# A change to a kernel

A Trainium2 kernel in raw Bass. Each change is traced through the code before it is run; then its result is given, and at the end why.

## The inputs

The reference program's inputs, by name, type and shape:

~~~text
L0_attn_x: float32 [2, 1024, 512]
L0_attn_wq: float32 [512, 512]
L0_attn_bq: float32 [512]
L0_attn_wk: float32 [512, 512]
L0_attn_bk: float32 [512]
L0_attn_wv: float32 [512, 512]
L0_attn_bv: float32 [512]
L0_attn_wo: float32 [512, 512]
L0_attn_bo: float32 [512]
L0_ffn_W_router: float32 [512, 8]
L0_ffn_W_gate: float32 [512, 1376]
L0_ffn_W_up: float32 [512, 1376]
L0_ffn_W_down: float32 [1376, 512]
L0_ffn_sA_gate: float32 [512, 8]
L0_ffn_sB_gate: float32 [8, 1376]
L0_ffn_sA_up: float32 [512, 8]
L0_ffn_sB_up: float32 [8, 1376]
L0_ffn_sA_down: float32 [1376, 8]
L0_ffn_sB_down: float32 [8, 512]
L0_ffn_A_gate: float32 [8, 512, 8]
L0_ffn_B_gate: float32 [8, 8, 1376]
L0_ffn_A_up: float32 [8, 512, 8]
L0_ffn_B_up: float32 [8, 8, 1376]
L0_ffn_A_down: float32 [8, 1376, 8]
L0_ffn_B_down: float32 [8, 8, 512]
L0_ffn_expert_bias: float32 [8]
~~~

## The kernel

This version passes the check below. Parts that the changes do not touch are left out, as marked.

~~~python
import math
from contextlib import ExitStack
import concourse.bass as bass
from concourse import mybir
ALU = mybir.AluOpType
ACT = mybir.ActivationFunctionType
AXX = mybir.AxisListType.X
F32 = mybir.dt.float32
F32R = mybir.dt.float32r
P = 128
BATCH, SEQ, D = 2, 1024, 512
TOK = BATCH * SEQ
KD = D // P
TILES = TOK // P
TB = SEQ // P
GT = 4
GN = GT * P
GROUPS = TOK // GN
GB = GROUPS // BATCH
HEADS, DK = 16, 32
E, R = 8, 8
TOP_K = 2
ER = E * R
DFF = 1376
FC = -(-DFF // P)
NZ = 2 * ER + 2 * R + E
AUG = P + 1
UPW = 2 * KD * P
UPB = 2 * 2 * P
UPC = UPW + UPB
DNC = D + ER + R
SH = ER
SL = ER + R
SH2 = 96
EPS_LN, EPS = 1e-5, 1e-8
RSCALE = 1.0 / R
ROUTE_STEPS = 10
INPUTS = {
# ... lines 39 to 43 left out
def program(nc, dram, out, scr_hi, scr_lo, scr_z, scr_att):
    ctx = ExitStack()
    with ctx:
        def sem(name):
            return ctx.enter_context(nc.semaphore(name))
        def sb(name, shape, dt=F32):
            return ctx.enter_context(nc.sbuf_tensor(name, shape, dt))
        ident = sb("ident_sb", [P, P])
        wtok = sb("wtok", [P, TILES, E])
        bdn = sb("bdn", [P, 2, D], F32R)
        up_raw = sb("up_raw", [P, FC, UPC])
        dn_raw = sb("dn_raw", [P, FC, DNC])
        kvacc = sb("kvacc", [P, BATCH, KD, AUG])
        bo_b = sb("bo_b", [P, D])
        bv_b = sb("bv_b", [P, D])
        bq_c = sb("bq_c", [P, KD])
        nbq = sb("nbq", [P, KD])
        base = -(-nc.sbuf_base // 32) * 32
        place = [base]
        def at(name, shape, dt=F32):
            size = 4 * math.prod(shape[1:])
            t = nc.alloc_sbuf_tensor_at(name, shape, dt, offset=place[0])
            place[0] += -(-size // 32) * 32
            assert place[0] <= nc.sbuf_usable_end, (name, place[0])
            return t
        x3_h = at("x3_h", [P, KD, GN], F32R)
        x3_l = at("x3_l", [P, KD, GN], F32R)
        m_h = at("m_h", [P, BATCH, KD, D], F32R)
        wq_at = place[0]
        wq_h = at("wq_h", [P, KD, D], F32R)
        wq_l = at("wq_l", [P, KD, D], F32R)
        qrelu = at("qrelu", [P, GN])
        qexp = at("qexp", [P, 2, GN])
        den = qexp[:, 0, :]
        m_l_at = place[0]
        m_l = at("m_l", [P, BATCH, KD, D], F32R)
        ksel = at("ksel", [P, BATCH, KD, HEADS])
        hrow = at("hrow", [P, KD, P], F32R)
        qf_at = place[0]
# ... lines 83 to 85 left out
        end_at = place[0]
        kcur = at("kcur", [P, KD, HEADS])
        rr = at("rr", [P, GN], F32R)
        x3r = at("x3r", [P, 2, D])
        place[0] = qf_at
        kvm = at("kvm", [P, KD, P])
        kvt_h = at("kvt_h", [P, KD, P], F32R)
        kvt_l = at("kvt_l", [P, KD, P], F32R)
        wo_h = at("wo_h", [P, KD, D], F32R)
        wo_l = at("wo_l", [P, KD, D], F32R)
        assert place[0] <= end_at - 4 * 4 * P
        place[0] = m_l_at
        w_raw = at("w_raw", [P, 2, KD, D])
        raw_end = place[0]
        place[0] = end_at
        hmask = at("hmask", [P, P])
        hcol = at("hcol", [P, KD, HEADS])
        hrow_raw = at("hrow_raw", [P, KD, P])
        bdn_raw = at("bdn_raw", [P, 2, D])
        place[0] = base
        wk_h = at("wk_h", [P, KD, D], F32R)
        wk_l = at("wk_l", [P, KD, D], F32R)
        wv_h = at("wv_h", [P, KD, D], F32R)
# ... lines 109 to 115 left out
        xn = at("xn", [P, D])
        assert place[0] <= m_l_at
        place[0] = raw_end
        xin = at("xin", [P, 2, D])
        kb = at("kb", [P, D])
        krelu = at("krelu", [P, D])
        kexp = at("kexp", [P, D])
        kf = at("kf", [P, 2, D])
        vf = at("vf", [P, 2, KD, AUG])
        stats = at("stats", [P, 6])
# ... lines 126 to 143 left out
        zf = at("zf", [P, 2, ER])
        zs = at("zs", [P, 2, R])
        zst = at("zst", [P, 2, 2, P], F32R)
        assert place[0] <= end_at - 4 * 4 * P
        place[0] = end_at - 4 * 4 * P
        zt = at("zt", [P, 2 * 2, P], F32R)
        assert place[0] <= end_at, (place[0], end_at)
        place[0] = base
# ... lines 152 to 169 left out
        bank = [ctx.enter_context(nc.psum_tensor(f"bank{i}", [P, 512], F32)) for i in range(2)]
        pair = ctx.enter_context(nc.psum_tensor("bank23", [P, 2, 512], F32))
        bank += [pair[:, 0, :], pair[:, 1, :]]
        bank += [ctx.enter_context(nc.psum_tensor(f"bank{i}", [P, 512], F32)) for i in range(4, 8)]
        ps_xt, ps_k, ps_kv, ps_v, ps_z, ps_zt = bank[0], bank[1], pair, bank[4], bank[5], bank[6]
        ps_q, ps_den, ps_exp, ps_att = [bank[0], bank[1]], bank[2], [bank[4], bank[5]], [bank[6], bank[7]]
        ps_out, ps_zd, ps_g, ps_u, ps_t = bank[0:4], bank[4], bank[5], bank[6], bank[7]
        consts_in = sem("consts_in")
# ... lines 178 to 195 left out
        k_ready = sem("k_ready")
        kb_done = sem("kb_done")
# ... lines 198 to 200 left out
        vf_done = sem("vf_done")
        z_ready = sem("z_ready")
# ... lines 203 to 207 left out
        kv_ready = sem("kv_ready")
        kvacc_done = sem("kvacc_done")
        zt_ready = sem("zt_ready")
        zt_done = sem("zt_done")
        scr_x = [sem("scr_x_even"), sem("scr_x_odd")]
# ... lines 213 to 220 left out
        act1 = sem("act1")
        pool1 = sem("pool1")
        s2_in = sem("s2_in")
        up_in = sem("up_in")
        dn_in = sem("dn_in")
        kvm_done = sem("kvm_done")
        kvt_ready = sem("kvt_ready")
        kvt_h_done = sem("kvt_h_done")
        kvt_l_done = sem("kvt_l_done")
        m_ready = sem("m_ready")
        m_h_done = sem("m_h_done")
        m_l_done = sem("m_l_done")
        w2_h = sem("w2_h")
        w2_l = sem("w2_l")
        x3_in = sem("x3_in")
# ... lines 236 to 238 left out
        qexp_done = sem("qexp_done")
        q_done = sem("q_done")
# ... lines 241 to 247 left out
        qnh_done = sem("qnh_done")
        qnl_done = sem("qnl_done")
        att_ready = sem("att_ready")
        x3r_in = [sem("x3r_even"), sem("x3r_odd")]
        xbo_done = sem("xbo_done")
        att_done = sem("att_done")
        att_out = sem("att_out")
# ... lines 255 to 277 left out
        kvb_done = sem("kvb_done")
        bdn_done = sem("bdn_done")
        out_done = sem("out_done")
        def wait(eng, s, value):
            if not isinstance(value, int) or value > 0:
                eng.wait_ge(s, value)
        def tiles(eng, body):
            body(0, 0, 0)
            with eng.Fori(0, TILES // 2 - 2) as p:
                body(2 * p + 1, p, 1)
                body(2 * p + 2, p + 1, 0)
            for t in range(TILES - 3, TILES):
                body(t, t // 2, t % 2)
        def ahead(t, n):
            return not isinstance(t, int) or t + n < TILES
        block = ctx.enter_context(nc.Block())
        @block.sync
        def _(sp):
            def load_x(t, s):
                sp.dma_start(xin[:, s, :], dram["x"][bass.ds(t * P, P), :]).then_inc(xin_done[s], 16)
            load_x(0, 0)
            load_x(1, 1)
            sp.dma_start(ident[:], dram["ident"]).then_inc(ident_in, 16)
            sp.dma_start(w_raw[:, 0], dram["wkT"]).then_inc(wk_in, 16)
            sp.dma_start(w_raw[:, 1], dram["wvT"]).then_inc(wv_in, 16)
            sp.dma_start(a_raw[:], dram["a_all"]).then_inc(a_in, 16)
            sp.wait_ge(ln_done, 1)
            load_x(2, 0)
            def x3_load(g):
                sp.dma_start(x3_h[:].bitcast(F32), scr_hi[:, :, bass.ds(g * GN, GN)]).then_inc(x3_in, 16)
                sp.dma_start(x3_l[:].bitcast(F32), scr_lo[:, :, bass.ds(g * GN, GN)]).then_inc(x3_in, 16)
            def store_z(t):
                sp.wait_ge(zt_done, t + 1)
                sp.dma_start(scr_z[:, :, bass.ds(t * P, P)], zt[:].bitcast(F32)).then_inc(scr_zd, 16)
            def stage1(t, s, more=True):
                if more:
                    sp.wait_ge(ln_done, t + 2)
                    load_x(t + 3, 1 - s)
                sp.wait_ge(xtl, t + 1)
                sp.dma_start(scr_hi[:, :, bass.ds(t * P, P)], xt_h[:, s].bitcast(F32)).then_inc(scr_x[s], 16)
                sp.dma_start(scr_lo[:, :, bass.ds(t * P, P)], xt_l[:, s].bitcast(F32)).then_inc(scr_x[s], 16)
# ... lines 319 to 321 left out
            sp.wait_ge(wset_l, 2)
            sp.dma_start(w_raw[:, 0], dram["woT"]).then_inc(s2_in, 16)
            sp.dma_start(w_raw[:, 1], dram["wqT"]).then_inc(s2_in, 16)
            def load_ffn(c):
                sp.dma_start(up_raw[:, bass.ds(c, 1)], dram["ffn_up"][:, bass.ds(c, 1)]).then_inc(up_in, 16)
                sp.dma_start(dn_raw[:, bass.ds(c, 1)], dram["ffn_dn"][:, bass.ds(c, 1)]).then_inc(dn_in, 16)
            with sp.Fori(0, TILES // 2 - 2) as p:
                stage1(2 * p + 1, 1)
# ... lines 330 to 335 left out
            stage1(TILES - 2, 0, more=False)
            store_z(TILES - 3)
            stage1(TILES - 1, 1, more=False)
            sp.wait_ge(z_ready, TILES)
            for s in range(2):
                sp.wait_ge(scr_x[s], 32 * TILES // 2)
            x3_load(0)
            store_z(TILES - 2)
            store_z(TILES - 1)
            def x4_load(g):
                for i, src in enumerate((scr_hi, scr_lo)):
                    sp.dma_start(x4[:, bass.ds(g % 2, 1), i].rearrange("p o k n -> p (o k) n").bitcast(F32),
                                 src[:, :, bass.ds(g * GN, GN)]).then_inc(x4_in, 16)
            def x3r_load(t, s):
                sp.dma_start(x3r[:, s, :], dram["x"][bass.ds(t * P, P), :]).then_inc(x3r_in[s], 16)
            def att_store(g, more):
                for j in range(GT):
                    t = g * GT + j
                    sp.wait_ge(att_done, t + 1)
                    sp.dma_start(scr_att[bass.ds(t * P, P), :], x3r[:, j % 2, :]).then_inc(att_out, 16)
                    sp.wait_ge(att_out, 16 * (t + 1))
                    if more or j + 2 < GT:
                        x3r_load(t + 2, j % 2)
            sp.wait_ge(bdn_done, 1)
            sp.wait_ge(m_l_done, BATCH * KD)
            x3r_load(0, 0)
            x3r_load(1, 1)
            sp.wait_ge(q_ready, KD)
            x3_load(1)
            early = TILES // 2 - 2
            for c in range(early, FC - GROUPS + 2):
                load_ffn(c)
            with sp.Fori(0, GROUPS - 2) as g:
                sp.wait_ge(q_ready, KD * (g + 2))
# ... lines 370 to 376 left out
            def z4_load(g):
                sp.dma_start(z4[:].bitcast(F32), scr_z[:, :, bass.ds(g * GN, GN)]).then_inc(z4_in, 16)
            def res_load(g):
                sp.dma_start(res[:], scr_att[bass.ds(g * GN, GN), :].rearrange("(j p) n -> p j n", p=P)).then_inc(res_in, 16)
            def store(g):
                for j in range(GT):
# ... lines 383 to 398 left out
        def _(pool):
# ... lines 400 to 422 left out
            def route(t):
# ... lines 424 to 439 left out
                tt(wtok[:, bass.ds(t, 1), :].rearrange("p o e -> p (o e)"), sel[:], ssum[:, 0:1].to_broadcast([P, E]),
                   ALU.mult).then_inc(route_done, 1)
            rstd_of(0)
            rstd_of(1)
# ... lines 444 to 448 left out
            def key_sums(g):
                wait(pool, den_ready, g)
                nc.gpsimd.tensor_copy(kcur[:], ksel[:, bass.ds(g // GB, 1)].rearrange("p o k n -> p (o k) n")
                                      ).then_inc(kcur_done, 1)
            def residual(g):
                for j in range(GT):
                    pool.wait_ge(x3r_in[j % 2], 16 * (2 * g + j // 2 + 1))
                    nc.gpsimd.tensor_tensor(x3r[:, j % 2, :], x3r[:, j % 2, :], bo_b[:], ALU.add).then_inc(xbo_done, 1)
            pool.wait_ge(bdn_done, 1)
            pool.wait_ge(m_l_done, BATCH * KD)
            key_sums(0)
            with pool.Fori(1, GROUPS) as g:
                key_sums(g)
                residual(g - 1)
            residual(GROUPS - 1)
        @block.scalar
        def _(act):
            def round_to(dst, src):
                return nc.scalar.activation(dst, src, ACT.Copy)
            def shared_cols(st):
                return st[:, :, 1, SH:].rearrange("p a (b c) -> p a b c", c=32)[:, :, :, 0:R]
            def tokens_hi(t, s, uses):
                act.wait_ge(xt_ready, t + 1)
                wait(act, scr_x[s], 32 * uses)
                round_to(xt_h[:, s].rearrange("p k n -> p (k n)"), ps_xt[:]).then_inc(xth, 1)
            def lora_hi(t):
                act.wait_ge(zf_done, t + 1)
                round_to(zst[:, :, :, 0:ER], zf[:].unsqueeze(2).to_broadcast([P, 2, 2, ER]))
                round_to(shared_cols(zst), zs[:].unsqueeze(2).to_broadcast([P, 2, 2, R])).then_inc(zhi_done, 1)
            def lora_out(t):
                act.wait_ge(zt_ready, t + 1)
                act.wait_ge(scr_zd, 16 * (t + 1))
                round_to(zt[:].rearrange("p k n -> p (k n)"), ps_zt[:]).then_inc(zt_done, 1)
            def stage1(t, half, s):
                act.wait_ge(kb_done, t + 1)
                nc.scalar.activation(krelu[:], kb[:], ACT.Relu, scale=-1.0).then_inc(act1, 1)
                act.wait_ge(act1, t + 1)
                wait(act, kf_done, t)
                nc.scalar.activation(kexp[:], krelu[:], ACT.Exp, scale=-1.0).then_inc(kexp_done, 1)
                if ahead(t, 1):
                    tokens_hi(t + 1, 1 - s, half + s)
                act.wait_ge(v_ready, t + 1)
                round_to(vf[:, s, :, 0:P], ps_v[:].rearrange("p (k n) -> p k n", n=P)).then_inc(vf_done, 1)
                if not (isinstance(t, int) and t == 0):
                    lora_hi(t - 1)
                act.wait_ge(zraw_done, t + 1)
                nc.scalar.activation(rexp[:], zraw[:, NZ - E:], ACT.Exp, scale=-1.0).then_inc(rexp_done, 1)
                if not (isinstance(t, int) and t == 0):
                    lora_out(t - 1)
            act.sem_inc(scr_zd, 16)
            tokens_hi(0, 0, 0)
            act.wait_ge(wk_in, 16)
            round_to(wk_h[:], w_raw[:, 0]).then_inc(wset_h, 1)
            act.wait_ge(wv_in, 16)
            round_to(wv_h[:], w_raw[:, 1]).then_inc(wset_h, 1)
            act.wait_ge(a_in, 16)
            round_to(a_h[:], a_raw[:]).then_inc(wset_h, 1)
            act.wait_ge(cleared, 1)
            tiles(act, stage1)
            lora_hi(TILES - 1)
            lora_out(TILES - 1)
            act.wait_ge(s2_in, 96)
            act.wait_ge(kv_ready, TILES)
            act.wait_ge(kvm_done, 1)
            round_to(wo_h[:], w_raw[:, 0]).then_inc(w2_h, 1)
            for b in range(BATCH):
                act.wait_ge(kvt_ready, b + 1)
                wait(act, m_ready, b * KD)
                round_to(kvt_h[:].rearrange("p k n -> p (k n)"), ps_zt[:]).then_inc(kvt_h_done, 1)
                if b == 0:
                    round_to(wq_h[:], w_raw[:, 1]).then_inc(w2_h, 1)
                for c in range(KD):
                    act.wait_ge(m_ready, b * KD + c + 1)
                    round_to(m_h[:, b, c], [ps_k, ps_v][c % 2][:]).then_inc(m_h_done, 1)
            round_to(hrow[:], hrow_raw[:]).then_inc(w2_h, 1)
            round_to(bdn[:], bdn_raw[:]).then_inc(w2_h, 1)
            def queries(g):
                for c in range(KD):
                    n = g * KD + c
                    act.wait_ge(q_ready, n + 1)
                    wait(act, qexp_done, n)
                    nc.scalar.activation(qrelu[:], ps_q[c % 2][:], ACT.Relu, scale=-1.0,
                                         bias=nbq[:, c:c + 1]).then_inc(qrelu_done, 1)
                    act.wait_ge(qrelu_done, n + 1)
                    wait(act, q_done, n - 1)
                    nc.scalar.activation(qexp[:, c % 2, :], qrelu[:], ACT.Exp, scale=-1.0).then_inc(qexp_done, 1)
            def normalised(g):
                act.wait_ge(rden_done, g + 1)
                round_to(rr[0:HEADS, :], den[0:HEADS, :]).then_inc(rr_h, 1)
                wait(act, att_ready, g * GT)
                for c in range(KD):
                    act.wait_ge(qn_done, g * KD + c + 1)
                    round_to(qn_h[:, c, :], qf[:, c, :]).then_inc(qnh_done, 1)
            act.wait_ge(m_l_done, BATCH * KD)
            act.wait_ge(rr_clear, 1)
            queries(0)
            normalised(0)
# ... lines 546 to 548 left out
            def split_up(c, s, through):
                act.wait_ge(u_ready, through + 1)
                round_to(up_h[:, s, :], up_raw[:, bass.ds(c, 1), :].rearrange("p o n -> p (o n)")).then_inc(uph_done, 1)
            def split_dn(c, s, through):
                act.wait_ge(d_done, through + 1)
                round_to(dn_h[:, s, :], dn_raw[:, bass.ds(c, 1), :].rearrange("p o n -> p (o n)")).then_inc(dnh_done, 1)
            def chunk(n, c, s, first=False, last=False, before=None):
                if not last:
                    split_up(c + 1, 1 - s, n)
# ... lines 558 to 604 left out
        def _(dve):
            def sub(dst, a, b):
                return nc.vector.tensor_tensor(dst, a, b.bitcast(F32), ALU.subtract)
            def clear():
                nc.vector.memset(kvacc[:], 0.0).then_inc(kvacc_done, 1)
                nc.vector.memset(zst[:].bitcast(F32), 0.0)
                nc.vector.memset(vf[:, :, :, P:AUG], 1.0).then_inc(cleared, 1)
                dve.wait_ge(cleared, 1)
# ... lines 613 to 628 left out
            def key_values(t, pair):
                dve.wait_ge(kv_ready, t + 1)
                acc = kvacc[:, bass.ds(pair // (TB // 2), 1)].rearrange("p o (a b) n -> p (o a) (b n)", b=2)
                nc.vector.tensor_tensor(acc, acc, ps_kv[:, :, 0:2 * AUG], ALU.add).then_inc(kvacc_done, 1)
                dve.wait_ge(kvacc_done, pair + 2)
# ... lines 634 to 636 left out
            def compare(t):
                dve.wait_ge(rden1_done, t + 1)
                nc.vector.reciprocal(score[:], rden1[:]).then_inc(score_done, 1)
                dve.wait_ge(score_done, 2 * t + 1)
                nc.vector.tensor_tensor(biased[:], score[:], eb_b[:], ALU.add).then_inc(score_done, 1)
                dve.wait_ge(score_done, 2 * t + 2)
                other = biased[:].unsqueeze(1).to_broadcast([P, E, E])
                own = biased[:].unsqueeze(2).to_broadcast([P, E, E])
                nc.vector.tensor_tensor(gt[:], other, own, ALU.is_gt)
                nc.vector.tensor_tensor(eq[:], other, own, ALU.is_equal).then_inc(ahead_done, 1)
            def select(t):
                dve.wait_ge(rank_done, t + 1)
                nc.vector.scalar_tensor_tensor(sel[:], rank[:], float(TOP_K), score[:], ALU.is_lt, ALU.mult
                                               ).then_inc(sel_done, 1)
            def lora_weighted(t):
                dve.wait_ge(route_done, t + 1)
                nc.vector.tensor_scalar(zs[:], zraw[:, 2 * ER:2 * ER + 2 * R].rearrange("p (a r) -> p a r", a=2),
                                        RSCALE, None, ALU.mult)
                weight = wtok[:, bass.ds(t, 1), :].unsqueeze(3).to_broadcast([P, 1, E, R])
                for a in range(2):
                    last = nc.vector.tensor_tensor(
                        zf[:, a:a + 1].rearrange("p a (e r) -> p a e r", e=E),
                        zraw[:, a * ER:(a + 1) * ER].rearrange("p (a e r) -> p a e r", a=1, e=E), weight, ALU.mult)
                last.then_inc(zf_done, 1)
            def lora_lo(t):
                dve.wait_ge(zf_done, t + 1)
                dve.wait_ge(zhi_done, t + 1)
                stack_lo(zst, zf, zs).then_inc(zst_done, 1)
            def stage1(t, half, s):
                first = isinstance(t, int) and t == 0
                if not first:
                    compare(t - 1)
                    select(t - 1)
                dve.wait_ge(k_ready, t + 1)
                nc.vector.tensor_tensor(kb[:], ps_k[:], bk_b[:], ALU.add).then_inc(kb_done, 1)
                if ahead(t, 2):
                    stats_of(t + 2, s, half + 1)
                dve.wait_ge(kexp_done, t + 1)
                nc.vector.scalar_tensor_tensor(kf[:, s, :], kb[:], 0.0, kexp[:], ALU.max, ALU.add).then_inc(kf_done, 1)
                if ahead(t, 1):
                    tokens_lo(t + 1, 1 - s)
                if not first:
                    lora_weighted(t - 1)
                if ahead(t, 2):
                    normalise(t + 2, s)
                if not first:
                    lora_lo(t - 1)
                dve.wait_ge(z_ready, t + 1)
                nc.vector.tensor_copy(zraw[:], ps_z[:, 0:NZ]).then_inc(zraw_done, 1)
                if s == 0 and not first:
                    key_values(t - 1, half - 1)
# ... lines 688 to 692 left out
            dve.wait_ge(wset_h, 1)
            sub(wk_l[:], w_raw[:, 0], wk_h[:]).then_inc(wset_l, 1)
            dve.wait_ge(wset_h, 2)
            sub(wv_l[:], w_raw[:, 1], wv_h[:]).then_inc(wset_l, 1)
            dve.wait_ge(wset_h, 3)
            sub(a_l[:], a_raw[:], a_h[:]).then_inc(wset_l, 1)
            clear()
            dve.wait_ge(consts_in, 96)
            tiles(dve, stage1)
            compare(TILES - 1)
            select(TILES - 1)
            lora_weighted(TILES - 1)
            lora_lo(TILES - 1)
            key_values(TILES - 1, TILES // 2 - 1)
            dve.wait_ge(s2_in, 96)
            nc.vector.tensor_scalar(nbq[:], bq_c[:], -1.0, None, ALU.mult)
            for b in range(BATCH):
                wait(dve, kvt_ready, b)
                for c in range(KD):
                    nc.vector.scalar_tensor_tensor(kvm[:, c, :], bv_b[:, c * P:(c + 1) * P], kvacc[:, b, c, P:AUG],
                                                   kvacc[:, b, c, 0:P], ALU.mult, ALU.add).then_inc(kvb_done, 1)
                dve.wait_ge(kvb_done, (b + 1) * KD)
                nc.vector.tensor_tensor(kvm[:], kvm[:], hmask[:].unsqueeze(1).to_broadcast([P, KD, P]),
                                        ALU.mult).then_inc(kvm_done, 1)
                nc.vector.tensor_tensor(ksel[:, b], hcol[:], kvacc[:, b, :, P:AUG].to_broadcast([P, KD, HEADS]), ALU.mult)
                if b == 0:
                    dve.wait_ge(w2_h, 1)
                    dve.wait_ge(zt_done, TILES)
                    sub(wo_l[:], w_raw[:, 0], wo_h[:]).then_inc(w2_l, 1)
                dve.wait_ge(kvt_h_done, b + 1)
                sub(kvt_l[:].rearrange("p k n -> p (k n)"), ps_zt[:], kvt_h[:].rearrange("p k n -> p (k n)")
                    ).then_inc(kvt_l_done, 1)
                for c in range(KD):
                    dve.wait_ge(m_h_done, b * KD + c + 1)
                    if b == 0 and c == 0:
                        dve.wait_ge(w2_h, 2)
                        sub(wq_l[:], w_raw[:, 1], wq_h[:]).then_inc(w2_l, 1)
                        dve.wait_ge(w2_l, 2)
                    sub(m_l[:, b, c], [ps_k, ps_v][c % 2][:], m_h[:, b, c]).then_inc(m_l_done, 1)
            dve.wait_ge(w2_h, 4)
            for r0, r1 in ((0, ER), (SH2, P)):
                last = sub(bdn[r0:r1, 1], bdn_raw[r0:r1, 1], bdn[r0:r1, 1])
            last.then_inc(bdn_done, 1)
            def queries(g):
                for c in range(KD):
                    n = g * KD + c
                    dve.wait_ge(qrelu_done, n + 1)
                    nc.vector.tensor_scalar(qf[:, c, :], ps_q[c % 2][:], bq_c[:, c:c + 1], 0.0, ALU.add, ALU.max
                                            ).then_inc(qmax_done, 1)
                    dve.wait_ge(qmax_done, n + 1)
                    dve.wait_ge(qexp_done, n + 1)
                    nc.vector.tensor_tensor(qf[:, c, :], qf[:, c, :], qexp[:, c % 2, :], ALU.add).then_inc(q_done, 1)
            def attention(g, js):
                for j in js:
                    t = g * GT + j
                    dve.wait_ge(att_ready, t + 1)
                    dve.wait_ge(xbo_done, t + 1)
                    nc.vector.tensor_tensor(x3r[:, j % 2, :], x3r[:, j % 2, :], ps_att[j % 2][:], ALU.add
                                            ).then_inc(att_done, 1)
            def group(g, first=False):
                queries(g)
                if not first:
                    attention(g - 1, (0, 1))
                dve.wait_ge(den_ready, g + 1)
                nc.vector.tensor_scalar(den[0:HEADS, :], ps_den[0:HEADS, :], EPS, None, ALU.add).then_inc(dene_done, 1)
                dve.wait_ge(dene_done, g + 1)
                nc.vector.reciprocal(den[0:HEADS, :], den[0:HEADS, :]).then_inc(rden_done, 1)
                dve.wait_ge(rden_done, g + 1)
                dve.wait_ge(rr_h, g + 1)
                sub(rr[DK:DK + HEADS, :], den[0:HEADS, :], rr[0:HEADS, :]).then_inc(rr_done, 1)
                if not first:
                    attention(g - 1, (2, 3))
# ... lines 765 to 849 left out
        def _(pe):
            def product(dst, lhs, rhs, start, stop, **kw):
                (lh, ll), (rh, rl) = lhs, rhs
                nc.tensor.matmul(dst, lh, rh, start=start, stop=False, **kw)
                nc.tensor.matmul(dst, lh, rl, start=False, stop=False, **kw)
                return nc.tensor.matmul(dst, ll, rh, start=False, stop=stop, **kw)
            def tile_of(dst, s, wh, wl):
                for k in range(KD):
                    last = product(dst, (xt_h[:, s, k, :], xt_l[:, s, k, :]), (wh[:, k, :], wl[:, k, :]),
                                   k == 0, k == KD - 1)
                return last
            def transpose_tokens(t):
                pe.wait_ge(ln_done, t + 1)
                wait(pe, xtl, t)
                for k in range(KD):
                    last = nc.tensor.transpose(ps_xt[:, k * P:(k + 1) * P], xn[:, k * P:(k + 1) * P], ident[:])
                last.then_inc(xt_ready, 1)
            def finish(t, pair, s):
                pe.wait_ge(kf_done, t + 1)
                pe.wait_ge(vf_done, t + 1)
                if s == 0:
                    pe.wait_ge(kvacc_done, pair + 1)
                for c in range(KD):
                    last = nc.tensor.matmul(ps_kv[:, c // 2, (c % 2) * AUG:(c % 2 + 1) * AUG],
                                            kf[:, s, c * P:(c + 1) * P], vf[:, s, c, :],
                                            start=(s == 0 and c % 2 == 0), stop=(s == 1), skip_group_check=True)
                last.then_inc(kv_ready, 1)
                pe.wait_ge(zst_done, t + 1)
                for k in range(4):
                    last = nc.tensor.transpose(ps_zt[:, k * P:(k + 1) * P], zst[:, k // 2, k % 2, :].bitcast(F32), ident[:])
                last.then_inc(zt_ready, 1)
            def stage1(t, half, s):
                first = isinstance(t, int) and t == 0
                pe.wait_ge(xtl, t + 1)
                wait(pe, kb_done, t)
                if first:
                    pe.wait_ge(wset_l, 1)
                tile_of(ps_k[:], s, wk_h, wk_l).then_inc(k_ready, 1)
                if ahead(t, 1):
                    transpose_tokens(t + 1)
                wait(pe, vf_done, t)
                if first:
                    pe.wait_ge(wset_l, 2)
                tile_of(ps_v[:], s, wv_h, wv_l).then_inc(v_ready, 1)
                wait(pe, zraw_done, t)
                if first:
                    pe.wait_ge(wset_l, 3)
                tile_of(ps_z[:, 0:NZ], s, a_h, a_l).then_inc(z_ready, 1)
                if not first:
                    finish(t - 1, half - 1 + s, 1 - s)
            pe.sem_inc(u_ready, 1)
            pe.sem_inc(d_done, 1)
            pe.wait_ge(ident_in, 16)
            transpose_tokens(0)
            tiles(pe, stage1)
            finish(TILES - 1, TILES // 2 - 1, 1)
            for b in range(BATCH):
                pe.wait_ge(kvm_done, b + 1)
                wait(pe, kvt_l_done, b)
                if b == 0:
                    pe.wait_ge(zt_done, TILES)
                for c in range(KD):
                    last = nc.tensor.transpose(ps_zt[:, c * P:(c + 1) * P], kvm[:, c, :], ident[:])
                last.then_inc(kvt_ready, 1)
                pe.wait_ge(kvt_l_done, b + 1)
                pe.wait_ge(w2_l, 1)
                for c in range(KD):
                    wait(pe, m_l_done, b * KD + c - 1)
                    product([ps_k, ps_v][c % 2][:], (kvt_h[:, c, :], kvt_l[:, c, :]), (wo_h[:, c, :], wo_l[:, c, :]),
                            True, True).then_inc(m_ready, 1)
            def queries(g):
                pe.wait_ge(x3_in, 32 * (g + 1))
                for c in range(KD):
                    wait(pe, qmax_done, g * KD + c - 1)
                    for k in range(KD):
                        cols = slice(c * P, (c + 1) * P)
                        last = product(ps_q[c % 2][:], (wq_h[:, k, cols], wq_l[:, k, cols]), (x3_h[:, k, :], x3_l[:, k, :]),
                                       k == 0, k == KD - 1)
                    last.then_inc(q_ready, 1)
            def denominators(g):
                pe.wait_ge(kcur_done, g + 1)
                pe.wait_ge(q_done, (g + 1) * KD)
                wait(pe, rden_done, g)
                for c in range(KD):
                    last = nc.tensor.matmul(ps_den[0:HEADS, :], kcur[:, c, :], qf[:, c, :], start=(c == 0), stop=(c == KD - 1))
                last.then_inc(den_ready, 1)
            def expand(g):
                pe.wait_ge(rr_done, g + 1)
                for c in range(KD):
                    wait(pe, qn_done, g * KD + c - 1)
                    nc.tensor.matmul(ps_exp[c % 2][:], hrow[:, c, :], rr[:], start=True, stop=True).then_inc(exp_ready, 1)
            def attention(g, js):
                pe.wait_ge(qnl_done, (g + 1) * KD)
                for j in js:
                    t = g * GT + j
                    if j >= 2:
                        pe.wait_ge(att_done, t - 1)
                    for c in range(KD):
                        rhs = [m[:, bass.ds(g // GB, 1), c, :].rearrange("p o n -> p (o n)") for m in (m_h, m_l)]
                        cols = slice(j * P, (j + 1) * P)
                        last = product(ps_att[j % 2][:], (qn_h[:, c, cols], qn_l[:, c, cols]), rhs, c == 0, c == KD - 1)
                    last.then_inc(att_ready, 1)
            pe.wait_ge(w2_l, 2)
            pe.wait_ge(m_l_done, BATCH * KD)
            queries(0)
            denominators(0)
            pe.wait_ge(w2_h, 3)
            expand(0)
            with pe.Fori(1, GROUPS) as g:
                queries(g)
                attention(g - 1, (0, 1))
                denominators(g)
                attention(g - 1, (2, 3))
                expand(g)
            attention(GROUPS - 1, range(GT))
            def gate_or_up(g, n, s, a, first=False):
                dst, free, ready = ((ps_g, silu_done, g_ready), (ps_u, h_done, u_ready))[a]
                pe.wait_ge(upl_done, n + 1)
# ... lines 968 to 981 left out
            def gate_up(g, n, s):
                gate_or_up(g, n, s, 0)
                gate_or_up(g, n, s, 1)
# ... lines 985 to 1046 left out
def kernel(**inputs):
# ... lines 1048 to 1053 left out
    def chunked(w):
        return np.ascontiguousarray(w.reshape(-1, P, w.shape[1]).transpose(1, 0, 2))
# ... lines 1056 to 1059 left out
    def experts_in(a):
        return a.transpose(1, 0, 2).reshape(a.shape[1], ER)
    def experts_out(b):
        return b.reshape(ER, b.shape[2])
# ... lines 1064 to 1100 left out
    for name, shape in INPUTS.items():
        feeds[f"in_{name}"] = np.ascontiguousarray(arrays[name])
        assert feeds[f"in_{name}"].shape == shape
        dram[name] = nc.dram_tensor(f"in_{name}", shape, F32, kind="ExternalInput").ap()
    out = nc.dram_tensor("out_0", (TOK, D), F32, kind="ExternalOutput").ap()
    scr_hi = nc.dram_tensor("scr_hi", (P, KD, TOK), F32, kind="Internal").ap()
    scr_lo = nc.dram_tensor("scr_lo", (P, KD, TOK), F32, kind="Internal").ap()
    scr_z = nc.dram_tensor("scr_z", (P, 4, TOK), F32, kind="Internal").ap()
    scr_att = nc.dram_tensor("scr_att", (TOK, D), F32, kind="Internal").ap()
# ... lines 1110 to 1113 left out
~~~

## The check

Each version is built for the chip and then run in the instruction-level simulator with its race detector on. The run must end, and the outputs must be finite and agree with the reference within bounds. A version can fail by a data race, a semaphore race, a deadlock, NaN or inf, wrong values, a read of memory that it has not written, or a refusal by the build. The simulator fills memory that was never written with NaN and refuses most reads of bytes that still belong to an earlier tile. The race detector takes semaphore waits and drains, with what follows from them, as order. Queue order serves between TensorE's matmuls and transposes, except in the row-tile case below; on another engine it does not order a compute instruction's write after an earlier compute instruction's read, whatever the distance. It also counts as data races, when nothing orders them, two engines on one PSUM bank and 32-partition quadrant, reads included; two matmuls from different row tiles of one tiling mode into one bank and quadrant; and two Pool instructions in which different Q7 cores both read or both write the same 16 partitions, the cores being counted from each operand's start partition. A wait on an engine's compute instruction covers its earlier compute instructions. Most reads of SBUF or PSUM bytes last written under another tensor's name are refused, padding included.

## Change 1, to the kernel above

~~~diff
--- before.py
+++ after.py
@@ -51,28 +51,33 @@
         ident = sb("ident_sb", [P, P])
         wtok = sb("wtok", [P, TILES, E])
         bdn = sb("bdn", [P, 2, D], F32R)
-        up_raw = sb("up_raw", [P, FC, UPC])
         dn_raw = sb("dn_raw", [P, FC, DNC])
         kvacc = sb("kvacc", [P, BATCH, KD, AUG])
         bo_b = sb("bo_b", [P, D])
-        bv_b = sb("bv_b", [P, D])
         bq_c = sb("bq_c", [P, KD])
         nbq = sb("nbq", [P, KD])
-        base = -(-nc.sbuf_base // 32) * 32
-        place = [base]
+        place = [-(-nc.sbuf_base // 32) * 32]
         def at(name, shape, dt=F32):
             size = 4 * math.prod(shape[1:])
             t = nc.alloc_sbuf_tensor_at(name, shape, dt, offset=place[0])
             place[0] += -(-size // 32) * 32
             assert place[0] <= nc.sbuf_usable_end, (name, place[0])
             return t
+        up_at = place[0]
+        up_raw = at("up_raw", [P, FC, UPC])
+        base = place[0]
+        LATE = -(-2 * KD * D // UPC)
+        place[0] = up_at + 4 * (FC - LATE) * UPC
+        wo_h = at("wo_h", [P, KD, D], F32R)
+        wo_l = at("wo_l", [P, KD, D], F32R)
+        assert place[0] <= base
+        place[0] = base
         x3_h = at("x3_h", [P, KD, GN], F32R)
         x3_l = at("x3_l", [P, KD, GN], F32R)
         m_h = at("m_h", [P, BATCH, KD, D], F32R)
         wq_at = place[0]
         wq_h = at("wq_h", [P, KD, D], F32R)
         wq_l = at("wq_l", [P, KD, D], F32R)
-        qrelu = at("qrelu", [P, GN])
         qexp = at("qexp", [P, 2, GN])
         den = qexp[:, 0, :]
         m_l_at = place[0]
@@ -86,14 +91,11 @@
         end_at = place[0]
         kcur = at("kcur", [P, KD, HEADS])
         rr = at("rr", [P, GN], F32R)
-        x3r = at("x3r", [P, 2, D])
+        x3r = at("x3r", [P, GT, D])
         place[0] = qf_at
-        kvm = at("kvm", [P, KD, P])
+        kvm = at("kvm", [P, BATCH, KD, P])
         kvt_h = at("kvt_h", [P, KD, P], F32R)
         kvt_l = at("kvt_l", [P, KD, P], F32R)
-        wo_h = at("wo_h", [P, KD, D], F32R)
-        wo_l = at("wo_l", [P, KD, D], F32R)
-        assert place[0] <= end_at - 4 * 4 * P
         place[0] = m_l_at
         w_raw = at("w_raw", [P, 2, KD, D])
         raw_end = place[0]
@@ -102,6 +104,7 @@
         hcol = at("hcol", [P, KD, HEADS])
         hrow_raw = at("hrow_raw", [P, KD, P])
         bdn_raw = at("bdn_raw", [P, 2, D])
+        bv_b = at("bv_b", [P, D])
         place[0] = base
         wk_h = at("wk_h", [P, KD, D], F32R)
         wk_l = at("wk_l", [P, KD, D], F32R)
@@ -116,10 +119,12 @@
         xn = at("xn", [P, D])
         assert place[0] <= m_l_at
         place[0] = raw_end
+        kexp = at("kexp", [P, D])
+        assert place[0] <= qf_at
+        place[0] = qf_at
         xin = at("xin", [P, 2, D])
         kb = at("kb", [P, D])
         krelu = at("krelu", [P, D])
-        kexp = at("kexp", [P, D])
         kf = at("kf", [P, 2, D])
         vf = at("vf", [P, 2, KD, AUG])
         stats = at("stats", [P, 6])
@@ -144,8 +149,6 @@
         zf = at("zf", [P, 2, ER])
         zs = at("zs", [P, 2, R])
         zst = at("zst", [P, 2, 2, P], F32R)
-        assert place[0] <= end_at - 4 * 4 * P
-        place[0] = end_at - 4 * 4 * P
         zt = at("zt", [P, 2 * 2, P], F32R)
         assert place[0] <= end_at, (place[0], end_at)
         place[0] = base
@@ -171,6 +174,7 @@
         pair = ctx.enter_context(nc.psum_tensor("bank23", [P, 2, 512], F32))
         bank += [pair[:, 0, :], pair[:, 1, :]]
         bank += [ctx.enter_context(nc.psum_tensor(f"bank{i}", [P, 512], F32)) for i in range(4, 8)]
+        ps_kvt = bank[0]
         ps_xt, ps_k, ps_kv, ps_v, ps_z, ps_zt = bank[0], bank[1], pair, bank[4], bank[5], bank[6]
         ps_q, ps_den, ps_exp, ps_att = [bank[0], bank[1]], bank[2], [bank[4], bank[5]], [bank[6], bank[7]]
         ps_out, ps_zd, ps_g, ps_u, ps_t = bank[0:4], bank[4], bank[5], bank[6], bank[7]
@@ -221,6 +225,8 @@
         act1 = sem("act1")
         pool1 = sem("pool1")
         s2_in = sem("s2_in")
+        ksel_done = sem("ksel_done")
+        nbq_done = sem("nbq_done")
         up_in = sem("up_in")
         dn_in = sem("dn_in")
         kvm_done = sem("kvm_done")
@@ -248,7 +254,7 @@
         qnh_done = sem("qnh_done")
         qnl_done = sem("qnl_done")
         att_ready = sem("att_ready")
-        x3r_in = [sem("x3r_even"), sem("x3r_odd")]
+        x3r_in = [sem(f"x3r_in{j}") for j in range(GT)]
         xbo_done = sem("xbo_done")
         att_done = sem("att_done")
         att_out = sem("att_out")
@@ -281,12 +287,14 @@
         def wait(eng, s, value):
             if not isinstance(value, int) or value > 0:
                 eng.wait_ge(s, value)
-        def tiles(eng, body):
+        def tiles(eng, body, before={}):
             body(0, 0, 0)
             with eng.Fori(0, TILES // 2 - 2) as p:
                 body(2 * p + 1, p, 1)
                 body(2 * p + 2, p + 1, 0)
             for t in range(TILES - 3, TILES):
+                if t in before:
+                    before[t]()
                 body(t, t // 2, t % 2)
         def ahead(t, n):
             return not isinstance(t, int) or t + n < TILES
@@ -336,7 +344,7 @@
             stage1(TILES - 2, 0, more=False)
             store_z(TILES - 3)
             stage1(TILES - 1, 1, more=False)
-            sp.wait_ge(z_ready, TILES)
+            sp.wait_ge(k_ready, TILES)
             for s in range(2):
                 sp.wait_ge(scr_x[s], 32 * TILES // 2)
             x3_load(0)
@@ -352,14 +360,15 @@
                 for j in range(GT):
                     t = g * GT + j
                     sp.wait_ge(att_done, t + 1)
-                    sp.dma_start(scr_att[bass.ds(t * P, P), :], x3r[:, j % 2, :]).then_inc(att_out, 16)
-                    sp.wait_ge(att_out, 16 * (t + 1))
-                    if more or j + 2 < GT:
-                        x3r_load(t + 2, j % 2)
+                    sp.dma_start(scr_att[bass.ds(t * P, P), :], x3r[:, j, :]).then_inc(att_out, 16)
+                if more:
+                    sp.wait_ge(att_out, 16 * GT * (g + 1))
+                    for j in range(GT):
+                        x3r_load((g + 1) * GT + j, j)
             sp.wait_ge(bdn_done, 1)
             sp.wait_ge(m_l_done, BATCH * KD)
-            x3r_load(0, 0)
-            x3r_load(1, 1)
+            for j in range(GT):
+                x3r_load(j, j)
             sp.wait_ge(q_ready, KD)
             x3_load(1)
             early = TILES // 2 - 2
@@ -452,15 +461,15 @@
                                       ).then_inc(kcur_done, 1)
             def residual(g):
                 for j in range(GT):
-                    pool.wait_ge(x3r_in[j % 2], 16 * (2 * g + j // 2 + 1))
-                    nc.gpsimd.tensor_tensor(x3r[:, j % 2, :], x3r[:, j % 2, :], bo_b[:], ALU.add).then_inc(xbo_done, 1)
+                    pool.wait_ge(x3r_in[j], 16 * (g + 1))
+                    nc.gpsimd.tensor_tensor(x3r[:, j, :], x3r[:, j, :], bo_b[:], ALU.add).then_inc(xbo_done, 1)
             pool.wait_ge(bdn_done, 1)
-            pool.wait_ge(m_l_done, BATCH * KD)
+            pool.wait_ge(ksel_done, BATCH)
             key_sums(0)
+            residual(0)
             with pool.Fori(1, GROUPS) as g:
                 key_sums(g)
-                residual(g - 1)
-            residual(GROUPS - 1)
+                residual(g)
         @block.scalar
         def _(act):
             def round_to(dst, src):
@@ -504,34 +513,39 @@
             act.wait_ge(a_in, 16)
             round_to(a_h[:], a_raw[:]).then_inc(wset_h, 1)
             act.wait_ge(cleared, 1)
-            tiles(act, stage1)
-            lora_hi(TILES - 1)
-            lora_out(TILES - 1)
-            act.wait_ge(s2_in, 96)
-            act.wait_ge(kv_ready, TILES)
-            act.wait_ge(kvm_done, 1)
-            round_to(wo_h[:], w_raw[:, 0]).then_inc(w2_h, 1)
-            for b in range(BATCH):
+            def before_last_tiles():
+                act.wait_ge(s2_in, 96)
+                round_to(wo_h[:], w_raw[:, 0]).then_inc(w2_h, 1)
+            tiles(act, stage1, {TILES - 3: before_last_tiles})
+            def kvt_hi(b):
                 act.wait_ge(kvt_ready, b + 1)
                 wait(act, m_ready, b * KD)
-                round_to(kvt_h[:].rearrange("p k n -> p (k n)"), ps_zt[:]).then_inc(kvt_h_done, 1)
-                if b == 0:
-                    round_to(wq_h[:], w_raw[:, 1]).then_inc(w2_h, 1)
+                round_to(kvt_h[:].rearrange("p k n -> p (k n)"), ps_kvt[:]).then_inc(kvt_h_done, 1)
+            def m_hi(b):
                 for c in range(KD):
                     act.wait_ge(m_ready, b * KD + c + 1)
                     round_to(m_h[:, b, c], [ps_k, ps_v][c % 2][:]).then_inc(m_h_done, 1)
+            kvt_hi(0)
+            act.wait_ge(z_ready, TILES)
+            for s in range(2):
+                act.wait_ge(scr_x[s], 32 * TILES // 2)
+            round_to(wq_h[:], w_raw[:, 1]).then_inc(w2_h, 1)
+            m_hi(0)
+            kvt_hi(1)
+            lora_hi(TILES - 1)
+            lora_out(TILES - 1)
+            m_hi(1)
             round_to(hrow[:], hrow_raw[:]).then_inc(w2_h, 1)
             round_to(bdn[:], bdn_raw[:]).then_inc(w2_h, 1)
             def queries(g):
                 for c in range(KD):
                     n = g * KD + c
                     act.wait_ge(q_ready, n + 1)
-                    wait(act, qexp_done, n)
-                    nc.scalar.activation(qrelu[:], ps_q[c % 2][:], ACT.Relu, scale=-1.0,
+                    wait(act, q_done, n - 1)
+                    nc.scalar.activation(qexp[:, c % 2, :], ps_q[c % 2][:], ACT.Relu, scale=-1.0,
                                          bias=nbq[:, c:c + 1]).then_inc(qrelu_done, 1)
                     act.wait_ge(qrelu_done, n + 1)
-                    wait(act, q_done, n - 1)
-                    nc.scalar.activation(qexp[:, c % 2, :], qrelu[:], ACT.Exp, scale=-1.0).then_inc(qexp_done, 1)
+                    nc.scalar.activation(qexp[:, c % 2, :], qexp[:, c % 2, :], ACT.Exp, scale=-1.0).then_inc(qexp_done, 1)
             def normalised(g):
                 act.wait_ge(rden_done, g + 1)
                 round_to(rr[0:HEADS, :], den[0:HEADS, :]).then_inc(rr_h, 1)
@@ -539,7 +553,7 @@
                 for c in range(KD):
                     act.wait_ge(qn_done, g * KD + c + 1)
                     round_to(qn_h[:, c, :], qf[:, c, :]).then_inc(qnh_done, 1)
-            act.wait_ge(m_l_done, BATCH * KD)
+            act.wait_ge(nbq_done, 1)
             act.wait_ge(rr_clear, 1)
             queries(0)
             normalised(0)
@@ -698,37 +712,43 @@
             sub(a_l[:], a_raw[:], a_h[:]).then_inc(wset_l, 1)
             clear()
             dve.wait_ge(consts_in, 96)
-            tiles(dve, stage1)
+            def before_last_tiles():
+                dve.wait_ge(w2_h, 1)
+                sub(wo_l[:], w_raw[:, 0], wo_h[:]).then_inc(w2_l, 1)
+            def heads_of(b):
+                for c in range(KD):
+                    nc.vector.scalar_tensor_tensor(kvm[:, b, c, :], bv_b[:, c * P:(c + 1) * P], kvacc[:, b, c, P:AUG],
+                                                   kvacc[:, b, c, 0:P], ALU.mult, ALU.add).then_inc(kvb_done, 1)
+                dve.wait_ge(kvb_done, (b + 1) * KD)
+                nc.vector.tensor_tensor(kvm[:, b], kvm[:, b], hmask[:].unsqueeze(1).to_broadcast([P, KD, P]),
+                                        ALU.mult).then_inc(kvm_done, 1)
+            tiles(dve, stage1, {TILES - 3: before_last_tiles, TILES - 1: lambda: heads_of(0)})
+            key_values(TILES - 1, TILES // 2 - 1)
+            def kvt_lo(b):
+                dve.wait_ge(kvt_h_done, b + 1)
+                sub(kvt_l[:].rearrange("p k n -> p (k n)"), ps_kvt[:], kvt_h[:].rearrange("p k n -> p (k n)")
+                    ).then_inc(kvt_l_done, 1)
+            def m_lo(b, cs):
+                for c in cs:
+                    dve.wait_ge(m_h_done, b * KD + c + 1)
+                    sub(m_l[:, b, c], [ps_k, ps_v][c % 2][:], m_h[:, b, c]).then_inc(m_l_done, 1)
+            kvt_lo(0)
+            heads_of(1)
             compare(TILES - 1)
             select(TILES - 1)
+            m_lo(0, (0, 1))
             lora_weighted(TILES - 1)
+            m_lo(0, (2, 3))
+            kvt_lo(1)
             lora_lo(TILES - 1)
-            key_values(TILES - 1, TILES // 2 - 1)
-            dve.wait_ge(s2_in, 96)
-            nc.vector.tensor_scalar(nbq[:], bq_c[:], -1.0, None, ALU.mult)
+            dve.wait_ge(w2_h, 2)
+            sub(wq_l[:], w_raw[:, 1], wq_h[:]).then_inc(w2_l, 1)
+            dve.wait_ge(w2_l, 2)
+            m_lo(1, range(KD))
             for b in range(BATCH):
-                wait(dve, kvt_ready, b)
-                for c in range(KD):
-                    nc.vector.scalar_tensor_tensor(kvm[:, c, :], bv_b[:, c * P:(c + 1) * P], kvacc[:, b, c, P:AUG],
-                                                   kvacc[:, b, c, 0:P], ALU.mult, ALU.add).then_inc(kvb_done, 1)
-                dve.wait_ge(kvb_done, (b + 1) * KD)
-                nc.vector.tensor_tensor(kvm[:], kvm[:], hmask[:].unsqueeze(1).to_broadcast([P, KD, P]),
-                                        ALU.mult).then_inc(kvm_done, 1)
-                nc.vector.tensor_tensor(ksel[:, b], hcol[:], kvacc[:, b, :, P:AUG].to_broadcast([P, KD, HEADS]), ALU.mult)
-                if b == 0:
-                    dve.wait_ge(w2_h, 1)
-                    dve.wait_ge(zt_done, TILES)
-                    sub(wo_l[:], w_raw[:, 0], wo_h[:]).then_inc(w2_l, 1)
-                dve.wait_ge(kvt_h_done, b + 1)
-                sub(kvt_l[:].rearrange("p k n -> p (k n)"), ps_zt[:], kvt_h[:].rearrange("p k n -> p (k n)")
-                    ).then_inc(kvt_l_done, 1)
-                for c in range(KD):
-                    dve.wait_ge(m_h_done, b * KD + c + 1)
-                    if b == 0 and c == 0:
-                        dve.wait_ge(w2_h, 2)
-                        sub(wq_l[:], w_raw[:, 1], wq_h[:]).then_inc(w2_l, 1)
-                        dve.wait_ge(w2_l, 2)
-                    sub(m_l[:, b, c], [ps_k, ps_v][c % 2][:], m_h[:, b, c]).then_inc(m_l_done, 1)
+                nc.vector.tensor_tensor(ksel[:, b], hcol[:], kvacc[:, b, :, P:AUG].to_broadcast([P, KD, HEADS]), ALU.mult
+                                        ).then_inc(ksel_done, 1)
+            nc.vector.tensor_scalar(nbq[:], bq_c[:], -1.0, None, ALU.mult).then_inc(nbq_done, 1)
             dve.wait_ge(w2_h, 4)
             for r0, r1 in ((0, ER), (SH2, P)):
                 last = sub(bdn[r0:r1, 1], bdn_raw[r0:r1, 1], bdn[r0:r1, 1])
@@ -747,7 +767,7 @@
                     t = g * GT + j
                     dve.wait_ge(att_ready, t + 1)
                     dve.wait_ge(xbo_done, t + 1)
-                    nc.vector.tensor_tensor(x3r[:, j % 2, :], x3r[:, j % 2, :], ps_att[j % 2][:], ALU.add
+                    nc.vector.tensor_tensor(x3r[:, j, :], x3r[:, j, :], ps_att[j % 2][:], ALU.add
                                             ).then_inc(att_done, 1)
             def group(g, first=False):
                 queries(g)
@@ -864,7 +884,7 @@
                 for k in range(KD):
                     last = nc.tensor.transpose(ps_xt[:, k * P:(k + 1) * P], xn[:, k * P:(k + 1) * P], ident[:])
                 last.then_inc(xt_ready, 1)
-            def finish(t, pair, s):
+            def keys_by_values(t, pair, s):
                 pe.wait_ge(kf_done, t + 1)
                 pe.wait_ge(vf_done, t + 1)
                 if s == 0:
@@ -874,6 +894,7 @@
                                             kf[:, s, c * P:(c + 1) * P], vf[:, s, c, :],
                                             start=(s == 0 and c % 2 == 0), stop=(s == 1), skip_group_check=True)
                 last.then_inc(kv_ready, 1)
+            def lora_transposed(t):
                 pe.wait_ge(zst_done, t + 1)
                 for k in range(4):
                     last = nc.tensor.transpose(ps_zt[:, k * P:(k + 1) * P], zst[:, k // 2, k % 2, :].bitcast(F32), ident[:])
@@ -896,30 +917,38 @@
                     pe.wait_ge(wset_l, 3)
                 tile_of(ps_z[:, 0:NZ], s, a_h, a_l).then_inc(z_ready, 1)
                 if not first:
-                    finish(t - 1, half - 1 + s, 1 - s)
+                    keys_by_values(t - 1, half - 1 + s, 1 - s)
+                    lora_transposed(t - 1)
             pe.sem_inc(u_ready, 1)
             pe.sem_inc(d_done, 1)
             pe.wait_ge(ident_in, 16)
             transpose_tokens(0)
             tiles(pe, stage1)
-            finish(TILES - 1, TILES // 2 - 1, 1)
-            for b in range(BATCH):
+            def kv_transposed(b):
                 pe.wait_ge(kvm_done, b + 1)
                 wait(pe, kvt_l_done, b)
-                if b == 0:
-                    pe.wait_ge(zt_done, TILES)
                 for c in range(KD):
-                    last = nc.tensor.transpose(ps_zt[:, c * P:(c + 1) * P], kvm[:, c, :], ident[:])
+                    last = nc.tensor.transpose(ps_kvt[:, c * P:(c + 1) * P], kvm[:, b, c, :], ident[:])
                 last.then_inc(kvt_ready, 1)
+            def m_of(b):
                 pe.wait_ge(kvt_l_done, b + 1)
                 pe.wait_ge(w2_l, 1)
                 for c in range(KD):
                     wait(pe, m_l_done, b * KD + c - 1)
                     product([ps_k, ps_v][c % 2][:], (kvt_h[:, c, :], kvt_l[:, c, :]), (wo_h[:, c, :], wo_l[:, c, :]),
                             True, True).then_inc(m_ready, 1)
-            def queries(g):
-                pe.wait_ge(x3_in, 32 * (g + 1))
-                for c in range(KD):
+            kv_transposed(0)
+            keys_by_values(TILES - 1, TILES // 2 - 1, 1)
+            pe.wait_ge(kb_done, TILES)
+            pe.wait_ge(vf_done, TILES)
+            m_of(0)
+            kv_transposed(1)
+            lora_transposed(TILES - 1)
+            m_of(1)
+            def queries(g, cs=range(KD)):
+                if 0 in cs:
+                    pe.wait_ge(x3_in, 32 * (g + 1))
+                for c in cs:
                     wait(pe, qmax_done, g * KD + c - 1)
                     for k in range(KD):
                         cols = slice(c * P, (c + 1) * P)
@@ -933,9 +962,9 @@
                 for c in range(KD):
                     last = nc.tensor.matmul(ps_den[0:HEADS, :], kcur[:, c, :], qf[:, c, :], start=(c == 0), stop=(c == KD - 1))
                 last.then_inc(den_ready, 1)
-            def expand(g):
+            def expand(g, cs):
                 pe.wait_ge(rr_done, g + 1)
-                for c in range(KD):
+                for c in cs:
                     wait(pe, qn_done, g * KD + c - 1)
                     nc.tensor.matmul(ps_exp[c % 2][:], hrow[:, c, :], rr[:], start=True, stop=True).then_inc(exp_ready, 1)
             def attention(g, js):
@@ -954,13 +983,21 @@
             queries(0)
             denominators(0)
             pe.wait_ge(w2_h, 3)
-            expand(0)
-            with pe.Fori(1, GROUPS) as g:
-                queries(g)
+            expand(0, (0, 1))
+            queries(1, (0,))
+            expand(0, (2, 3))
+            def group3(g, more=True):
+                queries(g, (1, 2, 3))
                 attention(g - 1, (0, 1))
                 denominators(g)
                 attention(g - 1, (2, 3))
-                expand(g)
+                expand(g, (0, 1))
+                if more:
+                    queries(g + 1, (0,))
+                expand(g, (2, 3))
+            with pe.Fori(1, GROUPS - 1) as g:
+                group3(g)
+            group3(GROUPS - 1, more=False)
             attention(GROUPS - 1, range(GT))
             def gate_or_up(g, n, s, a, first=False):
                 dst, free, ready = ((ps_g, silu_done, g_ready), (ps_u, h_done, u_ready))[a]
~~~

### Trace

1. Hunks in order.
- Layout: `up_raw` now goes through `at`. `wo_h`/`wo_l` sit on its last LATE chunks. `qrelu` is gone, `x3r` has 4 slots, and `kvm` has a batch dim at `qf_at`. `bv_b` follows `bdn_raw`, `kexp` is at `raw_end`, `xin` and the rest are at `qf_at`, and `zt` follows `zst`.
- PSUM: `ps_kvt = bank[0]`.
- Semaphores: `ksel_done`, `nbq_done`, four `x3r_in`. `tiles` gains `before`.
- SP: `k_ready` replaces `z_ready`; `att_store` waits once per group.
- Pool: waits `ksel_done`; `residual(g)` is one group earlier.
- ACT: `wo_h` before tile 13, a new tail order, and Relu/Exp in place in `qexp`.
- DVE: `wo_l` before tile 13, `heads_of(0)` before tile 15, and the tail interleaved.
- PE: `finish` is split, the tail reordered, and `queries(g+1,(0,))` put between the halves of `expand`.

2. Space. UPC = 1024+512 = 1536 and LATE = ceil(4096/1536) = 3. `wo_h`/`wo_l` take 16384 of 18432 bytes, chunks 8 to 10. `kexp`: raw_end = m_l_at+16384 and qf_at = m_l_at+16384+512+2048, so 2048 bytes fit. The highest end changes by +4096 (`x3r`) -2048 (`qrelu`) -2048 (`bv_b`) = 0. The `qf_at` region includes unprinted buffers (lines 126 to 143), so its total cannot be formed here. If `qf`, `qn_h`, `qn_l` take 24576, about 3456 bytes remain for them.

3. Can a chunk load hit `wo`? `early` = 6, so the printed `range(early, FC - GROUPS + 2)` loads 6, 7, 8 after `sp.wait_ge(q_ready, KD)`. PE reaches that count only after `m_of(1)`, the last reader of `wo`. Chunks 9 and 10 belong to the later loop. The load inside the stage 1 loop is unprinted; `early` fits 0 to 5. Closed by `q_ready`.

4. `wo_h` before tile 13. ACT waits `s2_in` 96 and DVE waits `w2_h` 1. DVE no longer waits on `s2_in`, but it reaches `hmask` through ACT's wait. ACT's tile 12 needs nothing from DVE's tile 13, because `lora_hi(11)` uses DVE tile 12. No cycle is visible; the issuers of the other four `s2_in` transfers are unprinted.

5. `heads_of(0)` writes `kvm[:, 0]` over `xin` slot 0. Is `normalise(14)` finished reading? `ln_done` leads through PE `xt_ready` and ACT `xth` to `xtl`, ahead of tile 15. `tokens_lo`'s body is unprinted, but its count follows the ACT rounding. Batch 0's pairs 0 to 3 are complete by tile 8. `heads_of(1)` follows `key_values(15, 7)`.

6. `kvt_h` lies over `kb` (4096 to 6144) and `kvt_l` over `krelu`. PE's `kv_transposed(0)` now precedes its `kf_done` 16 wait, so does ACT overwrite `kb` under DVE's `kf(15)`? ACT waited `zraw_done` 16 in tile 15, and DVE issues that copy after `kf(15)`, so the read is covered. DVE waited `kexp_done` 16 before writing `kvt_l`.

7. Bank 0: `ps_kvt` replaces `ps_xt`. PE waited `xtl` 16 in tile 15, the last reader. The second transpose waits `kvt_l_done` 1. `m_of(0)` writes banks 1 and 4 after `kb_done` and `vf_done` 16. Bank 6 still carries tile 15's `zt`; `lora_out(15)` precedes ACT's `m_hi(1)`, so `m_l_done` 8 protects `ps_att`.

8. Tail trip by trip.
- PE: kvt(0), KV(15), `m_of(0)`.
- DVE: `key_values` needs `kv_ready` 16; `kvt_lo(0)` gives 1, and PE makes `m_ready` 1 and 2.
- ACT: `wq_h`, then m_h 1, 2. DVE's `m_lo(0,(0,1))` releases PE's c=2 and 3.
- Pool's route needs `rexp_done` 16 and DVE's select, both earlier. `m_lo(0,(2,3))` follows, then kvt(1): PE needs `kvm_done` 2, ACT needs `m_ready` 4, DVE `kvt_lo(1)`.
- ACT `lora_hi(15)`, DVE `lora_lo(15)`, PE `zt`, ACT `lora_out(15)` needing the store of tile 14, then `m_of(1)`.
No cycle appears.

9. `w_raw` and `m_l`. m_l batch 0 covers woT: DVE's wo_l read reaches PE through `w2_l` 1 and returns through `m_h_done`. Batch 1 covers wqT, after `dve.wait_ge(w2_l, 2)`. `wq_h` waits `z_ready` 16 and both `scr_x`. `x3_h`/`x3_l` cover only `wk_h`/`wk_l`, so `k_ready` 16 suffices. `ksel`/`hrow` cover `kexp`, long after `kf_done` 16.

10. In-place exp. Slot c%2 was last read by `q` of n-2, and `wait(act, q_done, n - 1)` matches. Exp waits `qrelu_done`. Slot 0 is also `den`: n=4 needs `q_ready` 5, and PE issues that after `expand(0,(0,1))`, which waits `rr_done` 1. `nbq_done` comes after `m_l_done` 8 on DVE. Closed.

11. PE order. `queries(1,(0,))` needs `x3_in` 64 (SP after `q_ready` 4) and `qmax_done` 3, both independent of `expand(0,(2,3))`. In group 1, `queries(2,(0,))` needs x3_load(2), after `q_ready` 8, given by c=1..3. The last call has `more=False`. Each bank 0 product waits for its DVE reader.

12. `x3r`. Initial loads wait `bdn_done` and `m_l_done`, past `bv_b`, `bdn_raw` and `hrow_raw`. `residual(1)` waits 32 on each semaphore; SP loads after `att_out` 64, needing DVE att_done 4, which needs `kcur_done` 2, issued before `residual(1)`. No cycle. Within slot j, the store is awaited before reload.

13. Removed waits: with `more` false the last four stores are not awaited in `att_store`. Does `res_load(3)` reach `scr_att` unordered? Its calls and any wait on `att_out` lie in unprinted lines 383 to 398 and in other engines' left-out parts. Not decidable here.

14. `rr` covers `hcol`. `ksel` now reads `hcol` after the last `m_lo`. The writer behind `rr_clear` is unprinted; if it is DVE it would need a wait covering `ksel_done` or `bdn_done`. Undecided too. The final `zt` store against `qn_l` is likewise unprinted.

15. Weighing. Every printed reuse closes. The riskiest new access is `kvt_h` over `kb`, closed by `act.wait_ge(zraw_done, t + 1)`. What remains is mainly unprinted ordering around the last `scr_att` stores, `rr` and the final `zt` store; if one fails it would be a data race. The forecast is a pass.

Verdict before the run: it passes the check (chance of passing: 66 in 100).

### Result

The version passed the check.

## Why change 1 passed

A near version failed with a semaphore race:

~~~text
SemaphoreRace: SP (I-3509) waits for semaphore $184 att_out >= 16, which can be met by SP (I-310) (incremented it to 16) and also by SP (I-340) (incremented it to 64): on hardware the wait may pass after either.
~~~

From that version to this one:

~~~diff
--- before.py
+++ after.py
@@ -363,6 +363,6 @@
                     sp.dma_start(scr_att[bass.ds(t * P, P), :], x3r[:, j, :]).then_inc(att_out, 16)
                 if more:
+                    sp.wait_ge(att_out, 16 * GT * (g + 1))
                     for j in range(GT):
-                        sp.wait_ge(att_out, 16 * (g * GT + j + 1))
                         x3r_load((g + 1) * GT + j, j)
             sp.wait_ge(bdn_done, 1)
@@ -373,7 +373,5 @@
             x3_load(1)
             early = TILES // 2 - 2
-            for c in range(early, FC - LATE):
-                load_ffn(c)
-            for c in range(FC - LATE, FC - GROUPS + 2):
+            for c in range(early, FC - GROUPS + 2):
                 load_ffn(c)
             with sp.Fori(0, GROUPS - 2) as g:
~~~

The easiest break is in `att_store`. Four stores now go out on one semaphore, `att_out`, with no wait on `att_out` between them, and the four `x3r` slots are then reloaded.

The passing version waits once, with `sp.wait_ge(att_out, 16 * GT * (g + 1))`. For group 0 that is 64, the sum of all four stores, so no subset of them can meet it. SP issues group 1's stores only after that wait, so nothing later can fill the count either.

The near version waited inside the loop with `16 * (g * GT + j + 1)`, starting at 16 while up to four stores could be in flight. The message says that `att_out >= 16` can be met by I-310 (to 16) and also by I-340 (to 64). I-310 is likely store 0 and I-340 likely store 3. The message fits the checker's rule for DMAs that share a semaphore: an increment that a wait did not count races with it when it is ordered neither after the wait nor after the increments that the wait counted.

The Trainium skill's DMA page gives the chip's side: when DMAs in flight share a semaphore, increments from a later one can fill an earlier one's count. `x3r_load` could then overwrite slot 0 while its store still reads it, unless each write follows that read in one ring; on a chip, not run. In the kernel before the change, each store was followed by `sp.wait_ge(att_out, 16 * (t + 1))`, so only one was in flight.

The trace in hindsight. The forecast was right. Step 12 reached the deciding place ("SP loads after `att_out` 64"), but did not ask why one wait for the sum is sound where four stores share a semaphore.

Step 2 is false: "The highest end changes by +4096 (`x3r`) -2048 (`qrelu`) -2048 (`bv_b`) = 0". Among the printed buffers past `end_at`, the old top was `bdn_raw` at +6912, against 6400 for `x3r`. The new top is `x3r` at +10496, with `end_at` 4096 lower, so the change is -512.

Steps 13 and 14 left the last `scr_att` stores, `rr` over `hcol`, and the final `zt` store open on left-out lines. The pass settles them for the checker only. Steps 3 to 5 also leaned on unprinted lines.

To carry over. When a change lets several DMAs on one semaphore be in flight before the first wait, check that the wait asks for the full sum of all those issued before it, or that each increment it does not count is ordered after the wait or after the increments that it counted.
